# A change to a kernel

A Trainium2 kernel in raw Bass. Each change is traced through the code before it is run; then its result is given, and at the end why.

## The inputs

From the reference program:

~~~python
kernel_name = 'mk_decoder_postln_d1_seqx_r4_b80d73'
~~~

The reference program's inputs, by name, type and shape:

~~~text
x: float32 [2, 1024, 256]
ctx_1024: float32 [2, 64, 256]
mask_BxS2_ik0: int32 [2, 64]
L0_attn_qkv_w: float32 [768, 256]
L0_attn_qkv_b: float32 [768]
L0_attn_out_w: float32 [256, 256]
L0_attn_out_b: float32 [256]
L0_xattn_Wq: float32 [256, 256]
L0_xattn_Wk: float32 [256, 256]
L0_xattn_Wv: float32 [256, 256]
L0_xattn_Wo: float32 [256, 256]
L0_ffn_router_w: float32 [256, 16]
L0_ffn_router_b: float32 [16]
L0_ffn_w1: float32 [16, 256, 512]
L0_ffn_b1: float32 [16, 512]
L0_ffn_w2: float32 [16, 512, 256]
L0_ffn_b2: float32 [16, 256]
~~~

## The kernel

This version passes the check below. Parts that the changes do not touch are left out, as marked.

~~~python
from contextlib import ExitStack
import concourse.bass as bass
from concourse import mybir
from concourse.alu_op_type import AluOpType as ALU
F32 = mybir.dt.float32
F32R = mybir.dt.float32r
I32 = mybir.dt.int32
U32 = mybir.dt.uint32
ACT = mybir.ActivationFunctionType
AX = mybir.AxisListType
ds = bass.ds
P = 128
B, S, D = 2, 1024, 256
KD = D // P
NT = B * S // P
TPB = S // P
HEADS, DK, SK = 16, 16, 64
HPC = P // DK
HALF = P // 2
# ... lines 20 to 23 left out
E, K, I = 16, 4, 512
KI = I // P
CAP = B * S
SLOT = 256
RW = D + 2 * E
# ... lines 29 to 31 left out
TOKENS = B * S
LEAST = (TOKENS * K) // SLOT
PAIRS_LEAST = LEAST // 2
PAIRS_MOST = (LEAST + E) // 2
# ... lines 36 to 46 left out
BIAS = 2
def done(t):
    return t + 1 + BIAS
def tile_of(k):
    return 1 - k if isinstance(k, int) and k < 2 else k
# ... lines 52 to 61 left out
def pipeline(eng, n, stages, ramp=None, ramp_steps=0, ending=None, unrolled=0):
# ... lines 63 to 71 left out
    if pairs > 0:
        with eng.Fori(first // 2, first // 2 + pairs) as i:
            for q in range(2):
                for skew, fn in stages:
                    par = (q - skew) % 2
                    half = (q - skew - par) // 2
# ... lines 78 to 80 left out
def pipeline_upto(eng, more, stages, closing={}):
# ... lines 82 to 98 left out
def decoder_layer(nc, x, ctx, mask, qkv_w, qkv_b, out_w, out_b, wq, wk, wv, wo,
                  router_w, router_b, w1, b1, w2, b2, out):
    xg_dram = nc.dram_tensor("expert_rows", [E * CAP + SLOT, RW], F32, kind="Internal").ap()
    sums = [nc.dram_tensor(f"expert_sum{p}", [TOKENS + SLOT, D], F32, kind="Internal").ap() for p in range(2)]
# ... lines 103 to 106 left out
    with ExitStack() as stack:
        names = []
        def sem(name):
            return stack.enter_context(nc.semaphore(name))
        def count(name):
            s = sem(name)
            names.append(s)
            return s
        def sb(name, shape, dt=F32, where=stack):
            return where.enter_context(nc.sbuf_tensor(name, shape, dt))
        ps = stack.enter_context(nc.psum_tensor("ps", [P, 8, 512], F32))
        ident = sb("ident", [P, P])
        ones = sb("ones", [P, P])
        tri = sb("tri", [P, P])
        iota16i = sb("iota16i", [P, E], I32)
        iota16 = sb("iota16", [P, E])
        mhalf = sb("mhalf", [P, 1])
# ... lines 124 to 130 stand in the diff
        ve = sb("ve", [P, 2])
        rstd = sb("rstd", [P, 2])
        yres = sb("yres", [P, 2, D])
        xs = sb("xs", [P, 2, D])
        tab = sb("tab", [2, NSTEP], I32)
        more_pairs = sb("more_pairs", [1, 1], I32)
        even_i = sb("even_i", [P, PAIRS_MOST], I32)
        even = sb("even", [P, PAIRS_MOST])
        thr_i = sb("thr_i", [P, CAP // SLOT], I32)
        thr = sb("thr", [P, CAP // SLOT])
        trie = sb("trie", [P, E, E])
        sid_i = sb("sid_i", [NSTEP, 1], I32)
        sid = sb("sid", [NSTEP, 1])
        early = ExitStack()
        def sbe(name, shape, dt=F32):
            return sb(name, shape, dt, early)
        a_h, a_l = sbe("a_h", [P, KD, D], F32R), sbe("a_l", [P, KD, D], F32R)
        wvo_h, wvo_l = sbe("wvo_h", [P, KD, D], F32R), sbe("wvo_l", [P, KD, D], F32R)
        zeros = sbe("zeros", [P, SLOT // P, RW])
        spare_i = sbe("spare_i", [P, SLOT // P], I32)
# ... lines 151 to 219 left out
        shT = sbl("shT", [P, 4, P])
# ... lines 221 to 248 left out
        total = sbl("total", [P, NT, D])
        total2 = sbl("total2", [P, NT, D])
        ot = sbl("ot", [P, NT, D])
        tbn = sbl("tbn", [P, 2, 2, 6])
# ... lines 253 to 257 left out
        ld_out = sem("ld_out"); ld_qk = sem("ld_qk"); ld_v = sem("ld_v"); ld_wx = sem("ld_wx"); ld_c = sem("ld_c"); ld_zero = sem("ld_zero"); ld_b2 = sem("ld_b2"); ld_r = sem("ld_r")
        c_pool = sem("c_pool"); c_dve = sem("c_dve"); c_pe = sem("c_pe"); c_act = sem("c_act")
        passed = sem("passed")
        low_ok = sem("low_ok"); c_mm = sem("c_mm"); ident_0 = sem("ident_0"); ident_ok = sem("ident_ok"); mask_ok = sem("mask_ok"); kv_ok = sem("kv_ok"); z_ok = sem("z_ok")
        xT_ps = sem("xT_ps"); v_ps = sem("v_ps")
        vh = sem("vh"); vl = sem("vl"); xres = sem("xres"); xTh = sem("xTh"); xTl = sem("xTl")
# ... lines 264 to 268 left out
        cq_ps = count("cq_ps"); cqc = count("cqc"); cs_ps = count("cs_ps"); first_ok = sem("first_ok"); causal_ok = sem("causal_ok")
        cmx = count("cmx"); csub = count("csub"); cex = count("cex"); ctp = count("ctp"); ctpa = count("ctpa"); cpca = count("cpca"); cpc = count("cpc"); co_ps = count("co_ps")
# ... lines 271 to 273 left out
        x1a = count("x1a"); x1u = count("x1u"); lgb = count("lgb"); lmx = count("lmx")
        lex = count("lex"); l8 = count("l8"); lrest = count("lrest")
# ... lines 276 to 282 stand in the diff
        w1h = count("w1h"); w1l = count("w1l"); w2h = count("w2h"); w2l = count("w2l")
        gt = count("gt"); gth = count("gth"); gtl = count("gtl"); hps = count("hps"); gel = count("gel")
        hh = count("hh"); hl = count("hl"); yps = count("yps"); yok = count("yok")
# ... lines 286 to 294 stand in the diff
            pe.matmul(o, ah, bl, start=False, stop=False)
            return pe.matmul(o, al, bh, start=False, stop=last)
        f = lambda ap: ap.bitcast(F32)
        def router_of(kc):
            return x1w[:, kc, (1 - kc) * P:(1 - kc) * P + E]
        def halves(ap):
            return ap.rearrange("p (a d) -> p a d", a=2)
        summed = ps[:, 7, 0:2 * YP].rearrange("p (a c) -> p a c", c=YP)[:, :, 0:P]
        def store_tiles(q, half, src, a, size):
            q.dma_start(half[a * P:(a + size) * P, :].rearrange("(a p) d -> p a d", p=P), src[:, a:a + size, 0:D]).then_inc(ld_sum, 16)
        block = stack.enter_context(nc.Block())
        @block.sync
        def _(sp):
            sp.dma_start(n_out[:], out_w.rearrange("(k p) c -> p k c", p=P)).then_inc(ld_out, 16)
            sp.dma_start(n_qkv[:, 0:2 * KD], qkv_w[0:2 * D].rearrange("(k p) c -> p k c", p=P)).then_inc(ld_qk, 16)
            def load_x(t):
                sp.dma_start(x_all[:, 2 * t:2 * t + 2, 0:D], x_rows[t * 2 * P:(t + 1) * 2 * P, :].rearrange("(a p) d -> p a d", p=P)).then_inc(pair_in[t], 16)
# ... lines 312 to 321 left out
            for s in names:
                sp.sem_inc(s, BIAS)
            sp.wait_ge(z_ok, 1)
            for i in range(4):
                sp.dma_start(b2s[2 * E * i:2 * E * i + E], b2).then_inc(ld_b2, 16)
            with sp.Fori(0, E * CAP // (4 * SLOT)) as i:
                sp.dma_start(xg_dram[ds(i * (4 * SLOT), 4 * SLOT), :].rearrange("(g p c) d -> p g c d", g=4, p=P),
                             zeros[:].unsqueeze(1).broadcast_to([P, 4, SLOT // P, RW])).then_inc(ld_zero, 16)
# ... lines 330 to 343 stand in the diff
            def expert_of(t):
                return sp.value_load(tab[1:2, ds(t, 1)], min_val=0, max_val=E - 1)
            def load_rows(t, p, rx):
                sp.wait_ge(gt, freed(t))
                sp.wait_ge(hm, freed(t))
                sp.dma_start(xg[:, p], xg_dram[ds(rx, SLOT), :].rearrange("(c p) d -> p c d", p=P)).then_inc(f_x[p], 16)
            def load_up(t, p, re):
                sp.wait_ge(w1h, freed(t))
                sp.wait_ge(w1l, freed(t))
                sp.dma_start(w1f[:, p], w1_rows[ds(re * D, D), :].rearrange("(k p) h -> p k h", p=P)).then_inc(f_w1[p], 16)
            def load_down(t, p, re):
                sp.wait_ge(w2h, freed(t))
                sp.wait_ge(w2l, freed(t))
                sp.dma_start(w2f[:, p], w2_rows[ds(re * I, I), :].rearrange("(j p) d -> p j d", j=KI)).then_inc(f_w2[p], 16)
            first = expert_of(0)
# ... lines 359 to 366 stand in the diff
            def load_step(t, p, k):
                if not (isinstance(t, int) and t < 2):
# ... lines 369 to 385 stand in the diff
                load_sum(0, total, m)
            for c in range(2):
                sp.wait_ge(st_y[1][c], more * 16 + 16 * PAIRS_LEAST)
            for m in range(NT // 2):
                load_sum(1, total2, m)
            for m in range(NT // 2):
                sp.wait_ge(eo, 2 * m + 2)
                sp.dma_start(out_rows[m * 2 * P:(m + 1) * 2 * P, :].rearrange("(a p) d -> p a d", p=P), ot[:, 2 * m:2 * m + 2]).then_inc(st_o, 16)
            sp.wait_ge(st_o, 16 * (NT // 2))
        @block.gpsimd
        def _(pool):
            pool.memset(ident[:], 0.0).then_inc(ident_0, 1)
            pool.wait_ge(ident_0, 1)
            pool.affine_select(ident[:], ident[:], [[-1, P]], ALU.not_equal, 1.0, base=0, channel_multiplier=1).then_inc(ident_ok, 1)
# ... lines 400 to 405 left out
            pool.iota(thr_i[:], [[SLOT, CAP // SLOT]], base=1, channel_multiplier=0).then_inc(c_pool, 1)
            pool.iota(even_i[:], [[2, PAIRS_MOST]], base=0, channel_multiplier=0).then_inc(c_pool, 1)
            pool.iota(sid_i[:], [[1, 1]], base=0, channel_multiplier=1).then_inc(c_pool, 1)
            pool.memset(x_all[:, :, D:RW], 0.0).then_inc(c_pool, 1)
            pool.iota(home_i[:], [[P, NT]], base=0, channel_multiplier=1).then_inc(c_pool, 1)
            pool.wait_ge(ident_ok, 1)
            for kc in range(KD):
                pool.tensor_copy(x1w[:, kc, kc * E:kc * E + P], ident[:]).then_inc(ident_ok, 1)
# ... lines 414 to 423 left out
            pool.tensor_copy(x_all[:, :, HOME], home_i[:]).then_inc(c_pool, 1)
            pool.wait_ge(c_pool, 20)
            pool.tensor_scalar(taken[:, 1, 1], iota16[:], float(CAP), 1.0, ALU.mult, ALU.add).then_inc(c_pool, 1)
            pool.memset(zeros[:], 0.0).then_inc(c_pool, 1)
            pool.iota(spare_i[:], [[1, SLOT // P]], base=TOKENS, channel_multiplier=SLOT // P).then_inc(c_pool, 1)
            pool.memset(b2s[:], 0.0).then_inc(c_pool, 1)
            pool.wait_ge(c_pool, 24)
            pool.tensor_copy(zeros[:, :, HOME], spare_i[:]).then_inc(z_ok, 1)
# ... lines 432 to 435 left out
            pool.tensor_scalar(hide[:], keep[:], -1.0, -HIDDEN / HALF, ALU.add, ALU.mult).then_inc(mask_ok, 1)
# ... lines 437 to 442 left out
            for t in range(NT // 2):
                pool.wait_ge(xT_ps, t + 1)
                pool.tensor_tensor(x_all[:, 2 * t:2 * t + 2, 0:D], x_all[:, 2 * t:2 * t + 2, 0:D], vo[:].unsqueeze(1).broadcast_to([P, 2, D]), ALU.add).then_inc(xres, 1)
            pool.wait_ge(c_dve, SETUP_DVE)
            kv = 0
            def kv_step(ins, kv):
                ins.then_inc(kv_ok, 1)
                pool.wait_ge(kv_ok, kv + 1)
                return kv + 1
            for b in range(B):
                for hc in range(KD):
                    for r in range(2):
                        rows = slice(r * HALF, (r + 1) * HALF)
                        kv = kv_step(pool.tensor_tensor(kb[rows, b * KD + hc], kt[rows, hc, b * SK:(b + 1) * SK].unsqueeze(1).broadcast_to([HALF, HPT, SK]),
                                                        blk[rows, r * HPT:(r + 1) * HPT].unsqueeze(2).broadcast_to([HALF, HPT, SK]), ALU.mult), kv)
                for a in range(2):
                    rows = slice(a * SK, (a + 1) * SK)
                    kv = kv_step(pool.tensor_copy(vb[rows, b, :, a * VW:a * VW + DK],
                                                  v_sb[rows, b].rearrange("p (g h d) -> p g h d", h=2, d=DK)[:, :, a]), kv)
                    kv = kv_step(pool.memset(vb[rows, b, :, a * VW + DK:(a + 1) * VW], 1.0), kv)
# ... lines 463 to 466 left out
            def causal(t, p, k):
                if is_causal(t):
                    pool.wait_ge(first_ok, t - B + 1)
# ... lines 470 to 472 left out
                pool.wait_ge(cvar, done(t))
                pool.tensor_tensor(rstd[:, p:p + 1], ve[:, p:p + 1], mhalf[:], ALU.pow).then_inc(crst, 1)
# ... lines 475 to 481 stand in the diff
                pool.wait_ge(x2, done(t))
                pool.sem_inc(passed, 1)
            def dispatch(t, p, k):
                ready(t)
                for r in range(K):
                    send(t, p, k, r)
            def dispatch_half(t, p, k):
                ready(t)
                for r in range(K // 2):
                    send(t, p, k, r)
            def dispatch_other(t, p, k):
                for r in range(K // 2, K):
# ... lines 494 to 497 left out
            def dispatch_rest(t, p, k):
                for r in range(1, K):
                    send(t, p, k, r)
# ... lines 501 to 507 stand in the diff
                        fn(t - skew, (t - skew) % 2, (t - skew) // 2)
            def results(t, p, k):
# ... lines 510 to 516 stand in the diff
                pool.sem_inc(passed, 1)
                for c in range(2):
                    pool.indirect_dma_start(
                        out=sums[p], out_offset=bass.IndirectOffsetOnAxis(ap=home_row[:, p, c:c + 1], axis=0),
                        in_=yb[:, p, c], in_offset=None, compute_op=ALU.add).then_inc(st_y[p][c], 16)
            def results_halved(t, p, k):
# ... lines 523 to 525 left out
                for c in range(2):
                    if c == 0:
                        pool.wait_ge(yok_part, 1)
                    else:
                        pool.wait_ge(yok, done(t))
                    pool.sem_inc(passed, 1)
                    pool.indirect_dma_start(
                        out=sums[p], out_offset=bass.IndirectOffsetOnAxis(ap=home_row[:, p, c:c + 1], axis=0),
                        in_=yb[:, p, c], in_offset=None, compute_op=ALU.add).then_inc(st_y[p][c], 16)
            pool.wait_ge(tb, 1)
            more = pool.value_load(more_pairs[0:1, 0:1], min_val=0, max_val=PAIRS_MOST - PAIRS_LEAST)
            pipeline_upto(pool, more, [(3, results)], closing={(results, 2): results_halved})
            for m in range(NT // 2):
                pool.wait_ge(evar, m + 1)
                if m >= 2:
                    pool.wait_ge(eo, 2 * m - 2)
                pool.tensor_tensor(trstd[:, m % 2], tve[:, m % 2], mhalf[:].broadcast_to([P, 2]), ALU.pow).then_inc(erst, 1)
        @block.tensor
        def _(pe):
# ... lines 545 to 550 left out
            def turn_x(t):
                pe.wait_ge(pair_in[t], 16)
# ... lines 553 to 558 left out
            def values(t):
# ... lines 560 to 563 left out
                for a in range(2):
                    rows = slice((2 * t + a) * P, (2 * t + a + 1) * P)
# ... lines 566 to 704 left out
            def cquery_of(t, p, k):
                pe.wait_ge(cqc, freed(t) + 1)
                bank = query_bank(t)
# ... lines 708 to 715 left out
            def cscores_of(t, p, k):
                pe.wait_ge(cqc, done(t))
                if isinstance(t, int) and is_causal(t - 1):
                    pe.wait_ge(first_ok, t - B)
                else:
                    pe.wait_ge(csub, freed(t) + 1)
                for r in range(2):
                    rows = slice(r * HALF, (r + 1) * HALF)
                    pe.matmul(ps[:, r], ones_r[rows], hide_r[rows, p].rearrange("p h k -> p (h k)"), start=True, stop=False)
                for hc in range(KD):
                    for r in range(2):
                        rows = slice(r * HALF, (r + 1) * HALF)
# ... lines 728 to 730 left out
            def cturn_p(t, p, k):
                pe.wait_ge(cex, done(t))
                pe.wait_ge(cpc, freed(t) + 1)
# ... lines 734 to 747 left out
            def cattend_rest(t, p, k):
                pe.wait_ge(cpc, done(t))
# ... lines 750 to 755 left out
            def turn_o(t, p, k):
# ... lines 757 to 759 left out
                    pe.wait_ge(lcar, done(t - 2))
                pe.transpose(ps[:, 6, 0:P], octx[:, p, 0:P], ident[:])
# ... lines 762 to 777 stand in the diff
                    pe.wait_ge(x1c, done(NT - 1))
                pe.wait_ge(x2, freed(t) + 1)
# ... lines 780 to 787 left out
            def positions(t, p, k):
                pe.wait_ge(lmk, done(t))
                pe.wait_ge(lcar, freed(t) + 1)
# ... lines 791 to 799 stand in the diff
                    pe.wait_ge(kv_ok, B * (2 * KD + 4))
                    pe.wait_ge(mask_ok, 4 + B)
# ... lines 802 to 818 left out
            pe.wait_ge(cpc, done(NT - 1))
            pe.wait_ge(cqc, done(NT - 1))
# ... lines 821 to 829 stand in the diff
            pe.wait_ge(tb, 2)
# ... lines 831 to 837 stand in the diff
                pe.wait_ge(f_x[p], 16 * k + 16)
                pe.wait_ge(gtl, freed(t))
                for c in range(2):
                    for kc in range(KD):
                        mm = pe.transpose(ps[:, p, kc * SLOT + c * P:kc * SLOT + (c + 1) * P],
                                          xg[:, p, c, kc * P:(kc + 1) * P], ident[:])
                mm.then_inc(gt, 1)
            def up(t, p, k):
# ... lines 846 to 849 left out
                for j in range(KI):
                    for kc in range(KD):
                        mm = mm3(pe, ps[:, 2 + 2 * p + j // 2, (j % 2) * SLOT:(j % 2 + 1) * SLOT],
# ... lines 853 to 855 left out
            def down(t, p, k):
# ... lines 857 to 859 left out
                pe.wait_ge(yok, freed(t))
# ... lines 861 to 865 left out
            def down_halved(t, p, k):
                pe.wait_ge(w2l, done(t))
                pe.wait_ge(yok, freed(t))
# ... lines 869 to 871 left out
                        mm = mm3(pe, ps[:, 6 + p, c * D:(c + 1) * D], h_h[:, p, j, c * P:(c + 1) * P],
                                 h_l[:, p, j, c * P:(c + 1) * P], w2_h[:, p, j], w2_l[:, p, j], j == 0, j == KI - 1)
# ... lines 874 to 883 stand in the diff
                for dst, base in ((bq, 0), (bv, 2 * D)):
                    act.dma_start(dst[:, kc:kc + 1], qkv_b[base + kc * P:base + (kc + 1) * P].rearrange("(p o) -> p o", o=1)).then_inc(ld_c, 16)
            act.dma_start(bo[:], out_b.rearrange("(o d) -> o d", o=1).broadcast_to([P, D])).then_inc(ld_c, 16)
            act.dma_start(mask_i[:].rearrange("p b k -> p (b k)"),
                          mask.rearrange("b k -> (b k)").rearrange("(o n) -> o n", o=1).broadcast_to([P, B * SK])).then_inc(ld_c, 16)
            def x_high(t):
                act.wait_ge(xT_ps, t + 1)
                act.activation(xT_h[:, :, t * 2 * P:(t + 1) * 2 * P], ps[:, t % 2].rearrange("p (k c) -> p k c", k=KD), ACT.Copy).then_inc(xTh, 1)
            def v_high(t):
                act.wait_ge(v_ps, t + 1)
                act.activation(v_h[:, 2 * t:2 * t + 2].rearrange("p a d -> p (a d)"), ps[:, 2 + t % 2], ACT.Copy).then_inc(vh, 1)
            x_high(0)
            act.wait_ge(c_mm, 1)
            act.activation(a_h[:].rearrange("p k c -> p (k c)"), ps[:, 6], ACT.Copy).then_inc(c_act, 1)
            x_high(1)
            act.wait_ge(c_mm, 2)
            act.activation(wvo_h[:].rearrange("p k c -> p (k c)"), ps[:, 7], ACT.Copy).then_inc(c_act, 1)
# ... lines 901 to 903 left out
            def q_high_of(t, p, k):
                act.wait_ge(q_ps, done(k))
                act.wait_ge(s_ps, freed(t) + 1)
                for jc in range(KD):
                    ins = act.activation(q_h[:, jc].rearrange("p a c -> p (a c)"), ps[:, 6, jc * 2 * P:(jc + 1) * 2 * P], ACT.Identity,
                                         bias=u[:, jc:jc + 1])
                ins.then_inc(qh, 1)
            for t in range(NT // 2):
# ... lines 912 to 916 left out
                if t == 2:
                    act.wait_ge(c_pe, 2)
                    act.activation(wqT[:].rearrange("p k c -> p (k c)"), ps[:, 4], ACT.Copy).then_inc(c_act, 1)
                    act.wait_ge(c_pe, 5)
                    act.activation(woT[:, :, 0:P],
                                   ps[:, 7].rearrange("p (k c) -> p k c", k=KD)[:, :, 0:P], ACT.Copy).then_inc(c_act, 1)
                    act.activation(woT[:, :, YP:YW], ps[:, 7].rearrange("p (k c) -> p k c", k=KD)[:, :, P:D], ACT.Copy).then_inc(c_act, 1)
            def p_high(t, p, k):
                act.wait_ge(tp, done(t))
                act.wait_ge(o_ps, freed(t) + 1)
                act.activation(pT_h[:].rearrange("p k c -> p (k c)"), ps[:, 4:6].rearrange("p b c -> p (b c)"),
                               ACT.Copy).then_inc(pth, 1)
# ... lines 929 to 935 left out
            def x1_turned(t, p, k):
                act.wait_ge(t1, done(t))
                act.activation(x1T[:, :, ds(t * P, P)], ps[:, 7, D:2 * D].rearrange("p (k c) -> p k c", c=P),
                               ACT.Copy).then_inc(x1c, 1)
# ... lines 940 to 944 left out
            def q_copy(t, p, k):
                act.wait_ge(cq_ps, done(t))
                act.wait_ge(cs_ps, freed(t))
                act.activation(cq[:, p].rearrange("p k c -> p (k c)"), ps[:, query_bank(t), 0:D], ACT.Copy).then_inc(cqc, 1)
            def p_out(t, p, k):
                act.wait_ge(ctpa, done(t))
                act.wait_ge(co_ps, freed(t) + 1)
                act.activation(cpT[:, 0:PAIRS // 2].rearrange("p k c -> p (k c)"), ps[:, 2], ACT.Copy).then_inc(cpca, 1)
                act.wait_ge(ctp, done(t))
                act.activation(cpT[:, PAIRS // 2:PAIRS].rearrange("p k c -> p (k c)"), ps[:, 3], ACT.Copy).then_inc(cpc, 1)
            def o_out(t, p, k):
                act.wait_ge(cot, done(t))
                act.wait_ge(cy, freed(t) + 1)
                act.activation(oT[:, 0], ps[:, 6, 0:P], ACT.Copy).then_inc(coca, 1)
                act.activation(oT[:, 1], ps[:, 6, P:D], ACT.Copy).then_inc(coc, 1)
# ... lines 960 to 965 left out
            def x1_again(t, p, k):
                act.wait_ge(x1u, freed(t))
                act.activation(x1q[:, p], x1T[:, :, ds(p * S + tile_of(k) * P, P)], ACT.Copy).then_inc(x1a, 1)
            def neg_max(t, p, k):
                act.wait_ge(l8, done(t))
# ... lines 971 to 981 stand in the diff
                act.activation(lexp[:, p], lg[:, p, 0:E], ACT.Exp, bias=lmax[:, p:p + 1]).then_inc(lex, 1)
                if isinstance(t, int) and t == NT - 4:
# ... lines 984 to 986 left out
            def top_sum(t, p, k):
                act.wait_ge(lwi, freed(t))
                act.activation(top[:, p], mx8[:, p, PAD:PAD + K], ACT.Exp, bias=lmax[:, p:p + 1], accum_out=wsum[:, p:p + 1]).then_inc(lws, 1)
# ... lines 990 to 1002 left out
                     ramp=[(4, neg_max), (4, rexps), (4, top_sum), (3, o_out), (2, p_out), (0, q_out), (1, cexps), (2, x1_again)], ramp_steps=RAMP,
                     ending=[(2, p_out), (4, neg_max), (4, rexps), (4, top_sum), (3, o_out), (2, x1_again)], unrolled=UNROLLED)
# ... lines 1005 to 1015 stand in the diff
                act.wait_ge(hmon, done(t))
# ... lines 1017 to 1020 left out
                for c in range(2):
                    ins = act.activation(yb[:, p, c], ps[:, 6 + p, c * D:(c + 1) * D], ACT.Copy, scale=home_on[:, p, c, ds(expert, 1)])
                ins.then_inc(yok, 1)
            def y_out_halved(t, p, k):
                expert = act.value_load(tab[1:2, ds(t, 1)], min_val=0, max_val=E - 1)
# ... lines 1026 to 1030 left out
                for c in range(2):
                    act.activation(yb[:, p, c], ps[:, 6 + p, c * D:(c + 1) * D], ACT.Copy,
                                   scale=home_on[:, p, c, ds(expert, 1)]).then_inc(yok_part if c == 0 else yok, 1)
            def g_high(t, p, k):
                act.wait_ge(gt, done(t))
                act.wait_ge(hps, freed(t))
                act.activation(gT_h[:, p].rearrange("p k c -> p (k c)"), ps[:, p], ACT.Copy).then_inc(gth, 1)
            def w2_high(t, p, k):
                act.wait_ge(f_w2[p], 16 * k + 16)
                act.wait_ge(yps, freed(t))
                act.activation(w2_h[:, p], w2f[:, p], ACT.Copy).then_inc(w2h, 1)
            def gelus(t, p, k):
# ... lines 1043 to 1045 left out
                for j in range(KI):
                    ins = act.activation(hf[:, p, j], ps[:, 2 + 2 * p + j // 2, (j % 2) * SLOT:(j % 2 + 1) * SLOT],
                                         ACT.Gelu, bias=b1s[:, j, ds(t, 1)])
                ins.then_inc(gel, 1)
            def h_high(t, p, k):
                act.wait_ge(gel, done(t))
                act.wait_ge(yps, freed(t))
                act.activation(h_h[:, p], hf[:, p], ACT.Copy).then_inc(hh, 1)
            def gelus_halved(t, p, k):
# ... lines 1055 to 1058 left out
                for half in range(2):
                    js = slice(half * KI // 2, (half + 1) * KI // 2)
                    for j in range(js.start, js.stop):
                        ins = act.activation(hf[:, p, j], ps[:, 2 + 2 * p + j // 2, (j % 2) * SLOT:(j % 2 + 1) * SLOT],
                                             ACT.Gelu, bias=b1s[:, j, ds(t, 1)])
                    ins.then_inc(gel_part, 1)
                    act.wait_ge(gel_part, half + 1)
                    act.activation(h_h[:, p, js], hf[:, p, js], ACT.Copy).then_inc(hh_part, 1)
# ... lines 1067 to 1069 left out
            act.activation(b1s[:].rearrange("p j t -> p (j t)"), ps[:, 1, 2 * P:2 * P + KI * NSTEP], ACT.Copy).then_inc(b1_ok, 1)
            act.wait_ge(b1_ok, 1)
            act.wait_ge(tb, 1)
            more = act.value_load(more_pairs[0:1, 0:1], min_val=0, max_val=PAIRS_MOST - PAIRS_LEAST)
            pipeline_upto(act, more, [(3, y_out), (0, g_high), (1, w2_high), (1, gelus), (1, h_high)],
                          closing={(y_out, 2): y_out_halved, (gelus, 1): gelus_halved, (h_high, 1): no_high})
# ... lines 1076 to 1084 stand in the diff
            n = [0]
            def step(ins):
                n[0] += 1
                ins.then_inc(c_dve, 1)
# ... lines 1089 to 1131 left out
            def q_low_of(t, p, k):
                dve.wait_ge(qh, done(k))
                dve.wait_ge(s_ps, freed(t) + 1)
                for jc in range(KD):
                    ins = dve.scalar_tensor_tensor(q_l[:, jc].rearrange("p a c -> p (a c)"), ps[:, 6, jc * 2 * P:(jc + 1) * 2 * P], u[:, jc:jc + 1],
                                                   f(q_h[:, jc].rearrange("p a c -> p (a c)")), ALU.add, ALU.subtract)
                ins.then_inc(ql, 1)
# ... lines 1139 to 1174 left out
            def finish(t, p, k):
# ... lines 1176 to 1179 left out
                dve.scalar_tensor_tensor(yres[:, p], ps[:, 7, 0:D], rinv[:, p:p + 1],
                                         x_all[:, ds(t, 1), 0:D].rearrange("p a d -> p (a d)"), ALU.mult, ALU.add).then_inc(res, 1)
                dve.wait_ge(res, done(t))
                dve.bn_stats(bn[:, p], yres[:, p]).then_inc(bns, 1)
# ... lines 1184 to 1187 left out
                dve.tensor_scalar(ve[:, p:p + 1], mv[:, p, 1:2], EPS, None, ALU.add).then_inc(var, 1)
# ... lines 1189 to 1205 left out
            def head_max_of(t, p, k):
                if is_causal(t):
                    dve.wait_ge(causal_ok, t - B + 1)
# ... lines 1209 to 1239 left out
            def stats2(t, p, k):
                dve.wait_ge(cy, done(t))
                dve.bn_stats(bn[:, p], summed).then_inc(cbns, 1)
# ... lines 1243 to 1246 left out
            def var2(t, p, k):
                dve.wait_ge(cbna, done(t))
                dve.tensor_scalar(ve[:, p:p + 1], mv[:, p, 1:2], EPS, None, ALU.add).then_inc(cvar, 1)
# ... lines 1250 to 1253 left out
            def logits_out(t, p, k):
                dve.wait_ge(crst, done(t))
                dve.wait_ge(lex, freed(t))
                dve.scalar_tensor_tensor(lg[:, p, 0:E], ps[:, 7, P:P + E], rstd[:, p:p + 1], rb[:], ALU.mult, ALU.add).then_inc(lgb, 1)
# ... lines 1258 to 1278 left out
            def rows_of(t, p, k):
                dve.wait_ge(pos_ps, done(t))
                dve.wait_ge(lcar, freed(t) + 1)
                dve.tensor_tensor(taken[:, p], ps[:, 6, D:D + 2 * E].rearrange("p (a e) -> p a e", e=E),
                                  taken[:, 1 - p, 1].unsqueeze(1).broadcast_to([P, 2, E]), ALU.add).then_inc(lcar, 1)
# ... lines 1284 to 1290 left out
            def indices(t, p, k):
                dve.wait_ge(lat, done(t))
                dve.tensor_scalar(idx[:, ds(t, 1), :].rearrange("p a r -> p (a r)"), at8[:, p, 0:K], -1.0, None, ALU.add).then_inc(lidx, 1)
# ... lines 1294 to 1306 left out
            def tstep(ins):
                m[0] += 1
                ins.then_inc(tb_dve, 1)
# ... lines 1310 to 1352 left out
            def home_further(t, p, k):
                dve.wait_ge(hm, done(t))
                dve.wait_ge(hmrow, freed(t))
                dve.wait_ge(yok, freed(t))
# ... lines 1357 to 1365 left out
            def h_low_halved(t, p, k):
                dve.wait_ge(yps, freed(t))
                for half in range(2):
                    js = slice(half * KI // 2, (half + 1) * KI // 2)
                    dve.wait_ge(hh_part, half + 1)
# ... lines 1371 to 1376 left out
                dve.tensor_copy(home_row[:, p], home_on[:, p, :, E]).then_inc(hmrow, 1)
            dve.wait_ge(tb, 1)
# ... lines 1379 to 1402 stand in the diff
                for a in range(2):
                    dve.bn_aggr(tmv[:, m % 2, a], tbn[:, m % 2, a]).then_inc(ebna, 1)
                if m >= 1:
                    shifts(m - 1)
                dve.wait_ge(ebna, 2 * m + 2)
                if m >= 2:
                    dve.wait_ge(erst, m - 1)
                dve.tensor_scalar(tve[:, m % 2], tmv[:, m % 2, :, 1], EPS, None, ALU.add).then_inc(evar, 1)
# ... lines 1411 to 1428 left out
~~~

## The check

Each version is built for the chip and then run in the instruction-level simulator with its race detector on. The run must end, and the outputs must be finite and agree with the reference within bounds. A version can fail by a data race, a semaphore race, a deadlock, NaN or inf, wrong values, a read of memory that it has not written, or a refusal by the build. The simulator fills memory that was never written with NaN and refuses most reads of bytes that still belong to an earlier tile.

## Change 1, to the kernel above

~~~diff
--- before.py
+++ after.py
@@ -124,7 +124,7 @@
         taken = sb("taken", [P, 2, 2, E])
         x_all = sb("x_all", [P, NT, RW])
         idx = sb("idx", [P, NT, K], U32)
-        shares = sb("shares", [P, 2, B, 4 * 2 * E])
+        shares = sb("shares", [P, 2, 2, 4 * 2 * E])
         b2s = sb("b2s", [P, D])
         bn = sb("bn", [P, 2, 6])
         mv = sb("mv", [P, 2, 2])
@@ -276,7 +276,7 @@
         lmk = count("lmk"); lws = count("lws"); lwi = count("lwi")
         pos_ps = count("pos_ps"); lcar = count("lcar"); lpm = count("lpm"); lat = count("lat")
         lidx = count("lidx")
-        sc_dma = [[sem(f"sc_dma{p}{r}") for r in range(K)] for p in range(2)]
+        sc_dma = [sem(f"sc_dma{p}") for p in range(2)]
         tb = sem("tb"); tb_ps = sem("tb_ps"); tb_dve = sem("tb_dve"); b1_ok = sem("b1_ok")
         f_x = [sem("f_x0"), sem("f_x1")]; f_w1 = [sem("f_w10"), sem("f_w11")]
         f_w2 = [sem("f_w20"), sem("f_w21")]; lsh = count("lsh")
@@ -286,9 +286,10 @@
         st_y = [[sem(f"st_y{p}{c}") for c in range(2)] for p in range(2)]
         gel_part = sem("gel_part"); hh_part = sem("hh_part"); hl_part = sem("hl_part"); yok_part = sem("yok_part")
         hm = count("hm"); hmon = count("hmon"); hmrow = count("hmrow")
-        sh_in = sem("sh_in"); sh_pe = sem("sh_pe"); sh_act = sem("sh_act"); eb = sem("eb"); xb = sem("xb"); ld_sum = sem("ld_sum")
+        sh_in = sem("sh_in"); sh_pe = sem("sh_pe"); sh_act = sem("sh_act"); ld_sum = sem("ld_sum")
         pair_in = [sem(f"pair_in{m}") for m in range(NT // 2)]
-        etot = sem("etot"); pe_sum = sem("pe_sum"); ebns = sem("ebns"); ebna = sem("ebna"); evar = sem("evar"); erst = sem("erst"); shift_ok = sem("shift_ok"); eo = sem("eo")
+        odd_in = [sem(f"odd_in{m}") for m in range(NT // 2)]
+        pe_sum = sem("pe_sum"); ebns = sem("ebns"); ebna = sem("ebna"); evar = sem("evar"); erst = sem("erst"); shift_ok = sem("shift_ok"); eo = sem("eo")
         st_o = sem("st_o")
         def mm3(pe, o, ah, al, bh, bl, first, last):
             pe.matmul(o, ah, bh, start=first, stop=False)
@@ -330,14 +331,12 @@
             sp.dma_start(xg_dram[E * CAP:E * CAP + SLOT, :].rearrange("(p c) d -> p c d", p=P),
                          zeros[:]).then_inc(ld_zero, 16)
             sp.dma_start(sums[0][TOKENS:TOKENS + SLOT, :].rearrange("(p c) d -> p c d", p=P), zeros[:, :, 0:D]).then_inc(ld_zero, 16)
-            sp.dma_start(sums[1][TOKENS:TOKENS + SLOT, :].rearrange("(p c) d -> p c d", p=P), zeros[:, :, 0:D]).then_inc(ld_zero, 16)
+            with sp.Fori(0, TOKENS // SLOT + 1) as i:
+                sp.dma_start(sums[1][ds(i * SLOT, SLOT), :].rearrange("(p c) d -> p c d", p=P), zeros[:, :, 0:D]).then_inc(ld_sum, 16)
             for j in range(TPB // 2):
                 sp.wait_ge(x2, done(4 * j + 3))
                 for b in range(B):
                     store_tiles(sp, sums[0], x_all, b * TPB + 2 * j, 2)
-            sp.wait_ge(xb, 4)
-            for b in range(B):
-                store_tiles(sp, sums[1], total, b * TPB, 4)
             sp.wait_ge(tb, 1)
             def place_of(t):
                 return sp.value_load(tab[0:1, ds(t, 1)], min_val=0, max_val=E * CAP)
@@ -359,8 +358,7 @@
             load_up(0, 0, first)
             places = [place_of(t) for t in range(2)]
             for p in range(2):
-                for r in range(K):
-                    sp.wait_ge(sc_dma[p][r], 16 * (NT // 2))
+                sp.wait_ge(sc_dma[p], 16 * K * (NT // 2))
             for t in range(2):
                 load_rows(t, t, places[t])
             load_down(0, 0, first)
@@ -369,17 +367,13 @@
                     load_rows(t, p, place_of(t))
                 if not (isinstance(t, int) and t == 0):
                     load_up(t, p, expert_of(t))
-                if isinstance(t, int) and t == 1:
-                    sp.wait_ge(xb, 8)
-                    for b in range(B):
-                        store_tiles(sp, sums[1], total, b * TPB + 4, 4)
             def load_down_step(t, p, k):
                 if not (isinstance(t, int) and t == 0):
                     load_down(t, p, expert_of(t))
             more = sp.value_load(more_pairs[0:1, 0:1], min_val=0, max_val=PAIRS_MOST - PAIRS_LEAST)
             pipeline_upto(sp, more, [(0, load_step), (1, load_down_step)])
             def load_sum(p, half, m):
-                sp.dma_start(half[:, 2 * m:2 * m + 2], sums[p][m * 2 * P:(m + 1) * 2 * P, :].rearrange("(a p) d -> p a d", p=P)).then_inc(pair_in[m], 16)
+                sp.dma_start(half[:, 2 * m:2 * m + 2], sums[p][m * 2 * P:(m + 1) * 2 * P, :].rearrange("(a p) d -> p a d", p=P)).then_inc((pair_in, odd_in)[p][m], 16)
             for c in range(2):
                 sp.wait_ge(st_y[0][c], more * 16 + 16 * PAIRS_LEAST)
             for m in range(NT // 2):
@@ -475,7 +469,7 @@
             def send(t, p, k, r):
                 pool.indirect_dma_start(
                     out=xg_dram, out_offset=bass.IndirectOffsetOnAxis(ap=idx[:, t, r:r + 1], axis=0),
-                    in_=x_all[:, p * TPB + tile_of(k)], in_offset=None).then_inc(sc_dma[p][r], 16)
+                    in_=x_all[:, p * TPB + tile_of(k)], in_offset=None).then_inc(sc_dma[p], 16)
             def ready(t):
                 pool.wait_ge(lidx, done(t))
                 pool.wait_ge(lsh, done(t))
@@ -501,7 +495,7 @@
             steady = [(1, causal), (3, root2), (4, dispatch)]
             ending = [(4, dispatch_half), (3, root2), (4, dispatch_other)]
             closing = [(4, dispatch_first), (3, root2), (4, dispatch_rest)]
-            pool.wait_ge(ld_zero, 16 * (E * CAP // (4 * SLOT) + 3))
+            pool.wait_ge(ld_zero, 16 * (E * CAP // (4 * SLOT) + 2))
             for t in range(NT + 4):
                 for skew, fn in steady if t <= NT else ending if t == NT + 1 else closing:
                     if 0 <= t - skew < NT:
@@ -510,7 +504,7 @@
                 pool.wait_ge(yok, done(t))
                 pool.wait_ge(hmrow, done(t))
                 if isinstance(t, int) and t == 0:
-                    pool.wait_ge(ld_sum, 16 * (TPB + 4))
+                    pool.wait_ge(ld_sum, 16 * (TPB + TOKENS // SLOT + 1))
                 elif not (isinstance(t, int) and t < 2):
                     for c in range(2):
                         pool.wait_ge(st_y[p][c], 16 * k)
@@ -762,16 +756,16 @@
                 pe.transpose(ps[:, 6, P:D], octx[:, p, P:D], ident[:]).then_inc(cot, 1)
             def turn_shares(half, bank):
                 pe.wait_ge(sh_in, half + 1)
-                for b in range(B):
-                    mm = pe.transpose(ps[:, bank, b * P:(b + 1) * P], shares[:, half, b], ident[:])
+                for a in range(2):
+                    mm = pe.transpose(ps[:, bank, a * P:(a + 1) * P], shares[:, half, a], ident[:])
                 mm.then_inc(sh_pe, 1)
-            def bias_sums(half, bank):
+            def bias_sums(half):
                 pe.wait_ge(sh_act, half + 1)
-                for b in range(B):
+                for a in range(2):
                     for i in range(4):
                         rows = slice(2 * E * i, 2 * E * (i + 1))
-                        mm = pe.matmul(ps[:, bank + i, b * D:(b + 1) * D], shT[rows, half * B + b], b2s[rows], start=True, stop=True)
-                mm.then_inc(eb, 1)
+                        m = i // 2 * (NT // 4) + half * 2 + i % 2
+                        pe.matmul(ps[:, m, a * D:(a + 1) * D], shT[rows, half * 2 + a], b2s[rows], start=a == 0, stop=False, skip_group_check=True)
             def project(t, p, k):
                 pe.wait_ge(coca, done(t))
                 if isinstance(t, int) and t == 0:
@@ -791,9 +785,6 @@
                 pe.wait_ge(coc, done(upto(t, 1)))
                 pe.matmul(ps[:, 6, D:D + E], tri_r[:], mk[:, p], start=True, stop=True)
                 pe.matmul(ps[:, 6, D + E:D + 2 * E], ones_r[:], mk[:, p], start=True, stop=True).then_inc(pos_ps, 1)
-                if isinstance(t, int) and t == NT - 1:
-                    pe.wait_ge(cpc, done(NT - 1))
-                    bias_sums(0, 0)
             def last_scores(t, p, k):
                 scores(t, p, k)
                 if isinstance(t, int) and t == NT - 1:
@@ -821,9 +812,7 @@
             pe.wait_ge(lgb, done(NT - 1))
             pe.wait_ge(x2, done(NT - 1))
             turn_shares(1, 6)
-            bias_sums(1, 4)
             pe.wait_ge(tb_dve, TABLE_STEPS)
-            pe.wait_ge(xb, 4)
             pe.transpose(ps[0:2, 1, 0:NSTEP], tabf[:], ident[0:NSTEP, 0:NSTEP])
             pe.transpose(ps[0:E, 1, NSTEP:2 * NSTEP], stepe[:], ident[0:NSTEP, 0:NSTEP]).then_inc(tb_ps, 1)
             pe.wait_ge(ld_c, 16 * 7)
@@ -831,7 +820,7 @@
             for j in range(KI):
                 mm = pe.matmul(ps[:, 1, 2 * P + j * NSTEP:2 * P + (j + 1) * NSTEP], b1r[:, j * P:(j + 1) * P], stepeT[:], start=True, stop=True)
             mm.then_inc(tb_ps, 1)
-            pe.wait_ge(xb, 8)
+            pe.wait_ge(sh_act, 2)
             pe.wait_ge(tb, 1)
             pe.wait_ge(b1_ok, 1)
             def turn_g(t, p, k):
@@ -874,10 +863,15 @@
                 mm.then_inc(yps, 1)
             more = pe.value_load(more_pairs[0:1, 0:1], min_val=0, max_val=PAIRS_MOST - PAIRS_LEAST)
             pipeline_upto(pe, more, [(0, turn_g), (1, up), (2, down)], closing={(down, 1): down_halved})
-            for m in range(1, NT // 2):
-                pe.wait_ge(pair_in[m], 48)
-                pe.matmul(ps[:, m, 0:D], ident[:], total[:, 2 * m + 1], start=True, stop=False)
-                pe.matmul(ps[:, m, 0:D], ident[:], total2[:, 2 * m + 1], start=False, stop=True).then_inc(pe_sum, 1)
+            pe.wait_ge(yok, more * 2 + (2 * PAIRS_LEAST + BIAS))
+            for half in range(2):
+                bias_sums(half)
+            for m in range(NT // 2):
+                pe.wait_ge(pair_in[m], 32)
+                pe.matmul(ps[:, m], ident[:], total[:, 2 * m:2 * m + 2].rearrange("p a d -> p (a d)"), start=False, stop=False, skip_group_check=True)
+            for m in range(NT // 2):
+                pe.wait_ge(odd_in[m], 16)
+                pe.matmul(ps[:, m], ident[:], total2[:, 2 * m:2 * m + 2].rearrange("p a d -> p (a d)"), start=False, stop=True, skip_group_check=True).then_inc(pe_sum, 1)
         @block.scalar
         def _(act):
             for kc in range(KD):
@@ -971,11 +965,13 @@
                 act.activation(lmax[:, p:p + 1], mx8[:, p, PAD:PAD + 1], ACT.Copy, scale=-1.0).then_inc(lmx, 1)
             def pack_shares(half):
                 act.wait_ge(lsh, done(half * (NT // 2) + NT // 2 - 1))
-                act.activation(shares[:, half].rearrange("p b (a e) -> p b a e", e=2 * E),
-                               x_all[:].rearrange("p (b a) c -> p b a c", b=B)[:, :, half * 4:half * 4 + 4, D:RW], ACT.Copy).then_inc(sh_in, 1)
+                for a in range(2):
+                    ins = act.activation(shares[:, half, a].rearrange("p (b j e) -> p b j e", b=B, e=2 * E),
+                                         x_all[:].rearrange("p (b h j a) c -> p b h j a c", b=B, h=2, a=2)[:, :, half, :, a, D:RW], ACT.Copy)
+                ins.then_inc(sh_in, 1)
             def turned_shares(half, bank):
                 act.wait_ge(sh_pe, half + 1)
-                act.activation(shT[:, half * B:(half + 1) * B].rearrange("e g c -> e (g c)"), ps[:, bank, 0:B * P], ACT.Copy).then_inc(sh_act, 1)
+                act.activation(shT[:, half * 2:(half + 1) * 2].rearrange("e g c -> e (g c)"), ps[:, bank, 0:2 * P], ACT.Copy).then_inc(sh_act, 1)
             def rexps(t, p, k):
                 act.wait_ge(lmx, done(t))
                 act.wait_ge(lsh, freed(t))
@@ -1005,11 +1001,6 @@
             act.dma_start(b1r[:], b1).then_inc(ld_c, 16)
             pack_shares(1)
             turned_shares(1, 6)
-            for half in range(2):
-                act.wait_ge(eb, half + 1)
-                for i in range(4):
-                    a = half * 4 + i
-                    act.activation(total[:, a:a + TPB + 1:TPB], ps[:, a].rearrange("p (b d) -> p b d", d=D), ACT.Copy).then_inc(xb, 1)
             def y_out(t, p, k):
                 expert = act.value_load(tab[1:2, ds(t, 1)], min_val=0, max_val=E - 1)
                 act.wait_ge(yps, done(t))
@@ -1076,9 +1067,7 @@
             for m in range(NT // 2):
                 act.wait_ge(shift_ok, m + 1)
                 for a in range(2):
-                    if m >= 1 and a == 1:
-                        act.wait_ge(pe_sum, m)
-                    act.activation(ot[:, 2 * m + a], ps[:, m, 0:D] if m >= 1 and a == 1 else total[:, 2 * m + a], ACT.Identity,
+                    act.activation(ot[:, 2 * m + a], ps[:, m, a * D:(a + 1) * D], ACT.Identity,
                                    bias=shift[:, m % 2, a:a + 1], scale=trstd[:, m % 2, a:a + 1]).then_inc(eo, 1)
         @block.vector
         def _(dve):
@@ -1379,24 +1368,15 @@
             split_up(0, 0, 0)
             more = dve.value_load(more_pairs[0:1, 0:1], min_val=0, max_val=PAIRS_MOST - PAIRS_LEAST)
             pipeline_upto(dve, more, [(0, split_w1), (3, home_rows), (2, home_further), (0, home_in), (0, g_low), (1, w2_low), (1, h_low)], closing={(h_low, 1): h_low_halved})
-            def sum_of(m, a):
-                if m >= 1 and a == 1:
-                    return ps[:, m, 0:D]
-                return total[:, 2 * m + a]
             def shifts(m):
                 dve.wait_ge(erst, m + 1)
                 if m >= 2:
                     dve.wait_ge(eo, 2 * m - 2)
                 dve.scalar_tensor_tensor(shift[:, m % 2], tmv[:, m % 2, :, 0], -1.0, trstd[:, m % 2], ALU.mult, ALU.mult).then_inc(shift_ok, 1)
             for m in range(NT // 2):
-                dve.wait_ge(pair_in[m], 48)
-                tiles = slice(2 * m, 2 * m + (2 if m == 0 else 1))
-                dve.tensor_tensor(total[:, tiles], total[:, tiles], total2[:, tiles], ALU.add).then_inc(etot, 1)
-                dve.wait_ge(etot, m + 1)
+                dve.wait_ge(pe_sum, m + 1)
                 for a in range(2):
-                    if m >= 1 and a == 1:
-                        dve.wait_ge(pe_sum, m)
-                    dve.bn_stats(tbn[:, m % 2, a], sum_of(m, a)).then_inc(ebns, 1)
+                    dve.bn_stats(tbn[:, m % 2, a], ps[:, m, a * D:(a + 1) * D]).then_inc(ebns, 1)
                 dve.wait_ge(ebns, 2 * m + 2)
                 if m >= 2:
                     dve.wait_ge(shift_ok, m - 1)
~~~

### Trace

1. The diff, hunk by hunk.
- `shares` becomes `[P, 2, 2, 128]`; B is 2, so the size is unchanged.
- `sc_dma` shrinks from 8 semaphores to 2. `eb`, `xb`, `etot` go and `odd_in[8]` comes.
- SP zeroes all of `sums[1]` on `ld_sum`, and the stores of `total` into `sums[1]` go, with both `xb` waits.
- SP waits for `16 * K * (NT // 2)` per `sc_dma[p]`. `load_sum(1, ...)` signals `odd_in`.
- Pool: `send` uses `sc_dma[p]`, the `ld_zero` total drops by one DMA, and the `ld_sum` total changes.
- PE: `turn_shares` runs over `a`. `bias_sums` moves to the end and writes banks 0 to 7. The `xb` waits go and `sh_act` 2 comes. The final sums cover both tiles of each pair.
- ACT: `pack_shares` regroups, the copy to `total` goes, and `ot` reads PSUM.
- DVE: the add on `total` goes, and `bn_stats` reads PSUM after `pe_sum`.

2. DMA counts. The xg loop has 16*2048/1024 = 32 trips, plus the xg spare and the `sums[0]` spare: 34. The wait is 16*(32 + 2) = 544, exact. On `ld_sum` the new loop has 2048/256 + 1 = 9 trips, covering rows 0 to 2303, all of `[TOKENS + SLOT, D]`. The x2 stores are 4*2 = 8. Pool waits for 16*(8 + 9) = 272, again exact. Every DMA must land for either total, so no partial mix can satisfy them.

3. `sc_dma[p]`: 8 tiles of that parity times 4 sends is 32 DMAs, 512 counts, and SP waits for 16*4*8 = 512. The Trainium skill's DMA page warns that a shared semaphore can pass an intermediate wait before one transfer lands. The only printed wait is the full total, so that warning is answered. The new semaphore count is 6 + 3 fewer and 8 more.

4. Does anything still order the reads of `zeros`? It is an `early` buffer, and the `sums[1]` zeroing is now observed only by `pool.wait_ge(ld_sum, ...)` in `results(0)`. Formerly its one read of `zeros` counted in `ld_zero`, ahead of dispatch. If a buffer written in the first expert steps (`w1f`, say) reuses those bytes, no printed wait orders that write after these nine reads. SP issues both, but the skill denies completion order to DMAs of one issuing engine. If `total` or `total2` lies there, SP's wait on `st_y` follows pool's `ld_sum` wait and covers it. The lines that close `early` and place the late buffers are left out, so this remains an open risk, not a shown fault.

5. Share mapping. Tile t = 8b + 4h + 2j + a. ACT picks `[:, :, half, :, a, D:RW]`, leaving p, b, j, 32 columns; the output view is p, b, j, e, the same shape. After the transpose, rows 32*i with i = 2b + j belong to pair 4b + 2h + j. PE has `m = i // 2 * (NT // 4) + half * 2 + i % 2`: for i = 0, half = 0 it gives m = 0; for i = 3, half = 1 it gives 4 + 2 + 1 = 7. Column block a*D matches t = 2m + a. All eight banks are reached once per a.

6. Written bits. In bank m the a = 0 matmul has start=True on columns 0:256, and a = 1 has start=False on 256:512. The skill's PSUM page says the first one clears the bits of the whole 2 KiB bank over the quadrants written; M is 128, so all four. The a = 1 block therefore overwrites the stale expert data. The identity matmuls with start=False over 512 columns then add `total` and `total2`. 512 fp32 columns fill exactly one bank and meet the moving limit. Within one bank both bias matmuls use the same 32-row group i.

7. Bank reuse before `bias_sums`. PE waits for `more * 2 + (2 * PAIRS_LEAST + BIAS)`. With n steps the last `done(n-1)` is n + 2, and n = 2*(more + PAIRS_LEAST): equal. `y_out_halved` raises `yok` only for c = 1, so the count holds. The last `yok` follows the last gelu and y reads on ACT; the g reads precede `up` through `gtl` and ACT order. All eight banks are free.

8. Removed waits earlier on PE. After `positions(NT-1)` come `cpc`, `cqc`, `lgb` and `x2` waits, then `turn_shares(1, 6)`. It needs `sh_in` 2, raised by ACT in `pack_shares(1)`, later in ACT's order than the half 0 copy. The table transposes into bank 1 formerly followed `xb` 4, which protected bias results no longer there; `cpc` for NT-1 closes the earlier score reads of bank 1. Before the experts, `pe.wait_ge(sh_act, 2)` closes the bank 6 share read. `shT` is kept for the end in its own late buffer, and no printed line rewrites it.

9. Does anyone still wait on a dead semaphore? `eb`, `xb` and `etot` have lost all printed users. `pair_in[m]` reaches 16 from `load_x`, then 32 from `load_sum(0)`, and PE waits for 32; `odd_in[m]` gets its own 16. SP issues all `sums[0]` loads before the `st_y[1]` wait, while PE consumes in that same order. No cycle appears.

10. `total` before its first read: `load_sum(0, total, m)` now writes all of it, after `st_y[0]`. `sums[0]` holds x2 plus even results, `sums[1]` zero plus odd results, PSUM the shared bias. The value is the same sum as before.

11. The tail. For m = 0 DVE waits for `pe_sum` 1, then reads bank 0 twice. ACT reads bank 0 after `shift_ok` 1, which follows `erst`, `evar`, `ebna`, `ebns` on that bank. At m = 4 DVE reads bank 4 while ACT may read bank 3; at m = 7 `shifts(7)` follows the last statistics. PE's last write to bank m raises `pe_sum`, so no two engines meet in one bank.

12. Forecast. Counts, mapping, PSUM bits and bank order all close. The riskiest new PSUM access is the a = 1 matmul with start=False, closed by `start=a == 0` just before it in the same bank. What stays open is the lifetime of `zeros`, whose placement is left out; it would show as a data race. On the printed lines a pass is somewhat the likelier result.

Verdict before the run: it passes the check (chance of passing: 60 in 100).

### Result

The version passed the check. It also gave the right result on a Trainium2 chip.

## Why change 1 passed

A near version failed with a data race:

~~~text
PsumBankConflict: PSUM bank conflict (core 0): DVE READ(ps) and the earlier PE WRITE(ps) both use PSUM bank 0, partitions 0-31, and nothing orders them: the earlier instruction is PE instruction #3669 and engine DVE is only synchronized with PE instructions through #3662.
Prior Instruction I-3241 :  PE Matmult wait:S[pair_in4]>=32 out=[dt.float32@ps_set+256:[[4096, 128], [1, 256]]] in=[dt.float32@total_set+2048:[[4096, 128], [1, 256]], dt.float32@ident_set:[[128, 128], [1, 128]]] start_tensor_calc=False stop_tensor_calc=True tile_size=(128, 128) tile_position=(0, 0) 
[cut]
~~~

From that version to this one (the hunks that bear on the fault; 5 others are left out):

~~~diff
--- before.py
+++ after.py
@@ -302,6 +302,4 @@
             return ap.rearrange("p (a d) -> p a d", a=2)
         summed = ps[:, 7, 0:2 * YP].rearrange("p (a c) -> p a c", c=YP)[:, :, 0:P]
-        def tile_sum(a):
-            return ps[:, a % TPB, a // TPB * D:(a // TPB + 1) * D]
         def store_tiles(q, half, src, a, size):
             q.dma_start(half[a * P:(a + size) * P, :].rearrange("(a p) d -> p a d", p=P), src[:, a:a + size, 0:D]).then_inc(ld_sum, 16)
@@ -759,13 +757,14 @@
             def turn_shares(half, bank):
                 pe.wait_ge(sh_in, half + 1)
-                for b in range(B):
-                    mm = pe.transpose(ps[:, bank, b * P:(b + 1) * P], shares[:, half, b], ident[:])
+                for a in range(2):
+                    mm = pe.transpose(ps[:, bank, a * P:(a + 1) * P], shares[:, half, a], ident[:])
                 mm.then_inc(sh_pe, 1)
-            def bias_sums(half, bank):
+            def bias_sums(half):
                 pe.wait_ge(sh_act, half + 1)
-                for b in range(B):
+                for a in range(2):
                     for i in range(4):
                         rows = slice(2 * E * i, 2 * E * (i + 1))
-                        pe.matmul(ps[:, bank + i, b * D:(b + 1) * D], shT[rows, half * B + b], b2s[rows], start=b == 0, stop=False, skip_group_check=True)
+                        m = i // 2 * (NT // 4) + half * 2 + i % 2
+                        pe.matmul(ps[:, m, a * D:(a + 1) * D], shT[rows, half * 2 + a], b2s[rows], start=a == 0, stop=False, skip_group_check=True)
             def project(t, p, k):
                 pe.wait_ge(coca, done(t))
@@ -865,15 +864,13 @@
             more = pe.value_load(more_pairs[0:1, 0:1], min_val=0, max_val=PAIRS_MOST - PAIRS_LEAST)
             pipeline_upto(pe, more, [(0, turn_g), (1, up), (2, down)], closing={(down, 1): down_halved})
-            bias_sums(0, 0)
             pe.wait_ge(yok, more * 2 + (2 * PAIRS_LEAST + BIAS))
-            bias_sums(1, 4)
+            for half in range(2):
+                bias_sums(half)
             for m in range(NT // 2):
                 pe.wait_ge(pair_in[m], 32)
-                for a in range(2):
-                    mm = pe.matmul(tile_sum(2 * m + a), ident[:], total[:, 2 * m + a], start=False, stop=m == 0 or a == 0, skip_group_check=True)
-                mm.then_inc(pe_even, 1)
-            for m in range(1, NT // 2):
+                pe.matmul(ps[:, m], ident[:], total[:, 2 * m:2 * m + 2].rearrange("p a d -> p (a d)"), start=False, stop=False, skip_group_check=True)
+            for m in range(NT // 2):
                 pe.wait_ge(odd_in[m], 16)
-                pe.matmul(tile_sum(2 * m + 1), ident[:], total2[:, 2 * m + 1], start=False, stop=True, skip_group_check=True).then_inc(pe_sum, 1)
+                pe.matmul(ps[:, m], ident[:], total2[:, 2 * m:2 * m + 2].rearrange("p a d -> p (a d)"), start=False, stop=True, skip_group_check=True).then_inc(pe_sum, 1)
         @block.scalar
         def _(act):
@@ -1382,14 +1375,7 @@
                 dve.scalar_tensor_tensor(shift[:, m % 2], tmv[:, m % 2, :, 0], -1.0, trstd[:, m % 2], ALU.mult, ALU.mult).then_inc(shift_ok, 1)
             for m in range(NT // 2):
-                dve.wait_ge(pe_even, m + 1)
-                dve.wait_ge(odd_in[m], 16)
-                for a in range(2 if m == 0 else 1):
-                    ins = dve.tensor_tensor(total[:, 2 * m + a], tile_sum(2 * m + a), total2[:, 2 * m + a], ALU.add)
-                ins.then_inc(etot, 1)
-                dve.wait_ge(etot, m + 1)
+                dve.wait_ge(pe_sum, m + 1)
                 for a in range(2):
-                    if m >= 1 and a == 1:
-                        dve.wait_ge(pe_sum, m)
-                    dve.bn_stats(tbn[:, m % 2, a], sum_of(m, a)).then_inc(ebns, 1)
+                    dve.bn_stats(tbn[:, m % 2, a], ps[:, m, a * D:(a + 1) * D]).then_inc(ebns, 1)
                 dve.wait_ge(ebns, 2 * m + 2)
                 if m >= 2:
~~~

The easiest place to break was the tail, where PE fills all eight banks while DVE reads finished ones. The new layout keeps a pair inside one bank: `pe.matmul(ps[:, m], ident[:], total2[:, 2 * m:2 * m + 2]...)` is PE's last write to bank m and raises `pe_sum`. DVE's `dve.wait_ge(pe_sum, m + 1)` stands before both `bn_stats` reads of that bank, and ACT's reads follow through `shift_ok`.

The near version had `tile_sum(a)` as `ps[:, a % TPB, a // TPB * D:...]`, so tiles 0 and 8 shared bank 0. DVE waited for `pe_even` m + 1, which for m = 0 covers only tiles 0 and 1. The reported write goes to `ps_set+256` from `total_set+2048`, which is tile 8 (8 × 256), issued for `pair_in4`. From #3662 to #3669 is seven matmuls, tiles 2 to 8. The DVE read is not printed; it is likely the `tensor_tensor` on `tile_sum(0)` at m = 0.

The deciding rule comes from the message and the PSUM page: engines must be ordered per bank and quadrant, disjoint columns or not. The page says such overlaps raise `PSUM_COLLISION`; no chip run of the near version is shown here.

The trace in hindsight. The forecast was right. Step 11 decided it, with "PE's last write to bank m raises `pe_sum`"; step 12 ranked the written bits as riskier.

Step 11 is false in "At m = 4 DVE reads bank 4 while ACT may read bank 3": ACT's m = 3 needs `shift_ok` 4, raised by `shifts(3)`, which DVE issues at m = 4 after waiting for `ebns` 10. ACT can then be at bank 2 at most, so the conclusion stands.

Step 7 ("the g reads precede `up` through `gtl`") and step 8 (bank 1 score reads closed by `cpc`) rest on left-out lines. So does step 4, whose doubt over `zeros` the race detector's clean run settles for this build.

To carry over. When accumulation moves into PSUM and another engine reads finished tiles meanwhile, list every tile mapped to each bank and check that the reader's wait covers the last write to the whole bank, not only to its own columns, or that each later write to the bank waits for the reader.
